# A change to a kernel

A Trainium2 kernel in raw Bass. Each change is traced through the code before it is run; then its result is given, and at the end why.

## The inputs

The reference program's inputs, by name, type and shape:

~~~text
L0_attn_x: float32 [8, 512, 256]
L0_attn_w_gate: float32 [256, 4]
L0_attn_w_q: float32 [256, 128]
L0_attn_w_k: float32 [4, 256, 128]
L0_attn_w_v: float32 [4, 256, 256]
L0_attn_w_gk1: float32 [4, 256, 16]
L0_attn_w_gk2: float32 [4, 16, 128]
L0_attn_b_gk: float32 [4, 128]
L0_attn_w_ks: float32 [256, 128]
L0_attn_w_vs: float32 [256, 256]
L0_attn_w_gk1s: float32 [256, 16]
L0_attn_w_gk2s: float32 [16, 128]
L0_attn_b_gks: float32 [128]
L0_attn_w_g: float32 [256, 256]
L0_attn_w_o: float32 [256, 256]
L0_attn_norm_w: float32 [64]
L0_ffn_Ws: float32 [256, 8]
L0_ffn_bs: float32 [8]
L0_ffn_W1: float32 [8, 256, 1024]
L0_ffn_b1: float32 [8, 1024]
L0_ffn_W2: float32 [8, 1024, 256]
L0_ffn_b2: float32 [8, 256]
~~~

## The kernel

This version passes the check below. Parts that the changes do not touch are left out, as marked.

~~~python
from contextlib import ExitStack
import concourse.bass as bass
from concourse import mybir
F32 = mybir.dt.float32
F32R = mybir.dt.float32r
BF16 = mybir.dt.bfloat16
I32 = mybir.dt.int32
U32 = mybir.dt.uint32
I8 = mybir.dt.int8
ALU = mybir.AluOpType
ACT = mybir.ActivationFunctionType
AX = mybir.AxisListType.X
NB, S0, D = 8, 512, 256
NT = NB * S0
NM, NH = 4, 4
CAP = 256
EPS = 1e-5
RW = 468
WQ, WG, WK, WV, WO, WN = 0, 212, 468, 1108, 2388, 2644
NE, FF = 8, 1024
OZ = NM * CAP
QSCALE = 32.0 ** -0.5
class Lane:
    def __init__(self, eng, sem):
        self.eng, self.sem, self.n, self.seen = eng, sem, 0, {}
    def wait(self, *tokens):
        for t in tokens:
            if t is not None and self.seen.get(t[0].name, 0) < t[1]:
                self.eng.wait_ge(t[0], t[1])
                self.seen[t[0].name] = t[1]
    def mark(self, ins):
        self.n += 1
        ins.then_inc(self.sem, 1)
        return self.sem, self.n
class Chan:
    def __init__(self, sem):
        self.sem, self.n = sem, 0
    def mark(self, ins):
        self.n += 16
        ins.then_inc(self.sem, 16)
        return self.sem, self.n
ORDER = "xgbkdpt"
def build(nc: bass.Bass, x, w_gate, w_q, w_k, w_v, w_gk1, w_gk2, b_gk, w_ks, w_vs, w_gk1s, w_gk2s, b_gks,
          w_g, w_o, norm_w, Ws, bs, W1, b1, W2, b2, out, lim32=1280.0, lim64=2048.0):
    with ExitStack() as ctx:
        scope = [ctx]
        def sb(name, shape, dt=F32):
            return scope[-1].enter_context(nc.sbuf_tensor(name, shape, dt))
        def sem(name):
            return ctx.enter_context(nc.semaphore(name))
        PE = Lane(nc.tensor, sem("s_pe"))
        V = Lane(nc.vector, sem("s_v"))
        A = Lane(nc.scalar, sem("s_a"))
        G = Lane(nc.gpsimd, sem("s_g"))
        SP = Lane(nc.sync, sem("s_sp"))
        pe, v, a, g, sp = nc.tensor, nc.vector, nc.scalar, nc.gpsimd, nc.sync
        rows_d = [nc.dram_tensor(f"rows_d{b}", (S0 + 1, RW), F32, kind="Internal").ap() for b in range(NB)]
        o_d = [nc.dram_tensor(f"o_d{b}", (OZ + 1, D), F32, kind="Internal").ap() for b in range(NB)]
        xn2_d = nc.dram_tensor("xn2_d", (NT, D + NE), F32, kind="Internal").ap()
        out_f = out.rearrange("b s d -> (b s) d")
        TX, TQ, KZ, VB, AB, OB, UT, PF = [
            ctx.enter_context(nc.psum_tensor(n, [128, 512], F32))
            for n in ("TX", "TQ", "KZ", "VB", "AB", "OB", "UT", "PF")]
        ident = sb("ident", [128, 128])
        Pr = sb("Pr", [128, NE, 32])
        krow = sb("krow", [128, 8, 3])
        prow = sb("prow", [128, 8, 3])
        sgn = sb("sgn", [128, 3])
        cthr = sb("cthr", [128, 3])
        blk1 = sb("blk1", [128, 128], BF16)
        blkS = sb("blkS", [128, 128], BF16)
        triS = sb("triS", [128, 128], BF16)
        difM = sb("difM", [128, 128], BF16)
        ic128 = sb("ic128", [128, 128], BF16)
        slot = sb("slot", [128, 32])
        n128 = sb("n128", [128, 32])
        gcol = sb("gcol", [128, 1])
        b1c = sb("b1c", [128, NE, 8])
        scope.append(ctx.enter_context(ExitStack()))
        epsc = sb("epsc", [128, 1])
        zrow = sb("zrow", [1, RW])
        sufU = sb("sufU", [128, 128], BF16)
        ones_b = sb("ones_b", [128, 128], BF16)
        ones_f = sb("ones_f", [128, 128])
        iota_s = sb("iota_s", [128, CAP], BF16)
        idv = sb("idv", [128, 2, 4], BF16)
        ltm = sb("ltm", [128, 4, 4, 4])
        scm = sb("scm", [128, 256])
        rsm = sb("rsm", [128, 16])
        moff = sb("moff", [128, 16])
        amask = sb("amask", [128, 4, 4, 32], I8)
        bdm = sb("bdm", [128, 4, 64])
        wh = sb("wh", [128, 2, WN], F32R)
        wl = sb("wl", [128, 2, WN], F32R)
        w2 = sb("w2", [128, 5, 128])
# ... lines 96 to 98 left out
        c_w = [Chan(sem(f"c_w{i}")) for i in range(8)]
        c_x = [Chan(sem(f"c_x{i}")) for i in range(3)]
        c_r = [Chan(sem(f"c_r{i}")) for i in range(2)]
        c_z = Chan(sem("c_z"))
        a.preload_act_table_set("natural_log_exp_and_others")
        tk = {}
        t0 = G.mark(g.memset(ident[:, :], 0.0))
        tk["eps"] = G.mark(g.memset(epsc[:, :], EPS))
        t1 = G.mark(g.memset(ones_b[:, :], 1.0))
        t2 = G.mark(g.memset(ones_f[:, :], 1.0))
        t3 = G.mark(g.memset(zrow[:, :], 0.0))
        t4 = G.mark(g.memset(w2[:, :, :], 0.0))
        tk["w2z"] = t4
        t5 = G.mark(g.memset(amask[:, :, :, :], 1))
        t6 = G.mark(g.memset(ltm[:, :, :, :], 1.0))
        t7 = G.mark(g.memset(scm[:, :], 1.0))
        t8 = G.mark(g.memset(rsm[:, :], 1.0))
        t8 = G.mark(g.memset(blk1[:, :], 1.0))
        t8 = G.mark(g.memset(difM[:, :], 0.0))
        t8 = G.mark(g.memset(gcol[:, :], 256.0))
        g.memset(sgn[:, 0:2], 1.0)
        g.memset(sgn[:, 2:3], -1.0)
        g.memset(cthr[:, 0:2], 512.0)
        g.memset(cthr[:, 2:3], -3072.0)
        for r in range(8):
            step = float(1 << (14 if r == 0 else 14 - 2 * r))
            for c in range(3):
                k = c + 1 if r else 1
                g.memset(krow[:, r, c:c + 1], step * (1 if c < 2 else -1))
                t8 = G.mark(g.memset(prow[:, r, c:c + 1], (k * step - 0.5) * (1 if c < 2 else -1)))
        G.wait(t8)
        g.affine_select(out=ident[:, :], in_=ident[:, :], compare_op=ALU.not_equal, fill=1.0, base=0,
                        pattern=[[-1, 128]], channel_multiplier=1)
        G.wait(t8)
        g.affine_select(out=sufU[:, :], in_=ones_b[:, :], compare_op=ALU.is_ge, fill=0.0, base=0,
                        pattern=[[-1, 128]], channel_multiplier=1)
        g.affine_select(out=amask[:, :, :, :], in_=amask[:, :, :, :], compare_op=ALU.is_ge, fill=0.0, base=0,
                        pattern=[[32, 4], [0, 4], [1, 32]], channel_multiplier=-1)
        t9 = G.mark(g.affine_select(out=bdm[:, :, :], in_=ones_f[:, :].rearrange("p (a c) -> p a c", a=2)[:, 0:1, :].to_broadcast([128, 4, 64]),
                                    compare_op=ALU.is_ge, fill=0.0, base=0,
                                    pattern=[[-32, 4], [0, 64]], channel_multiplier=1))
        v3 = "p (a c) -> p a c"
        t10 = G.mark(g.affine_select(out=blk1[:, :].rearrange(v3, c=16), in_=blk1[:, :].rearrange(v3, c=16), compare_op=ALU.is_ge,
                                     fill=0.0, base=0, pattern=[[-16, 8], [0, 16]], channel_multiplier=1))
        G.wait(t9, t10)
        t10 = G.mark(g.affine_select(out=blk1[:, :].rearrange(v3, c=16), in_=blk1[:, :].rearrange(v3, c=16), compare_op=ALU.is_ge,
                                     fill=0.0, base=15, pattern=[[16, 8], [0, 16]], channel_multiplier=-1))
        g.affine_select(out=triS[:, :], in_=ones_b[:, :], compare_op=ALU.is_gt, fill=0.0, base=0,
                        pattern=[[1, 128]], channel_multiplier=-1)
        t11 = G.mark(g.affine_select(out=difM[:, :], in_=difM[:, :], compare_op=ALU.not_equal, fill=1.0, base=0,
                                     pattern=[[-1, 128]], channel_multiplier=1))
        G.wait(t10, t11)
        g.affine_select(out=blkS[:, :], in_=blk1[:, :], compare_op=ALU.is_gt, fill=0.0, base=0,
                        pattern=[[1, 128]], channel_multiplier=-1)
        g.affine_select(out=difM[:, :], in_=difM[:, :], compare_op=ALU.not_equal, fill=-1.0, base=1,
                        pattern=[[-1, 128]], channel_multiplier=1)
        g.iota(ic128[:, :], pattern=[[1, 128]], base=0, channel_multiplier=0, allow_small_or_imprecise_dtypes=True)
        g.iota(slot[:, :], pattern=[[128, 32]], base=0, channel_multiplier=1, allow_small_or_imprecise_dtypes=True)
        g.iota(n128[:, :], pattern=[[-128, 32]], base=0, channel_multiplier=0, allow_small_or_imprecise_dtypes=True)
        for e in range(NE):
            t12 = G.mark(g.affine_select(out=gcol[:, :], in_=gcol[:, :], compare_op=ALU.not_equal,
                                         fill=0.0 if e == 0 else 256.0 - 4096.0, base=-16 * e, pattern=[[0, 1]],
                                         channel_multiplier=1))
            G.wait(t12)
        g.affine_select(out=bdm[:, :, :], in_=bdm[:, :, :], compare_op=ALU.is_ge, fill=0.0, base=31,
                        pattern=[[32, 4], [0, 64]], channel_multiplier=-1)
        g.affine_select(out=ltm[:, :, :, :], in_=ltm[:, :, :, :], compare_op=ALU.is_gt, fill=0.0, base=0,
                        pattern=[[0, 4], [1, 4], [-1, 4]], channel_multiplier=0)
        g.affine_select(out=scm[:, :], in_=scm[:, :], compare_op=ALU.is_gt, fill=0.0, base=0,
                        pattern=[[0, 2], [1, 128]], channel_multiplier=0)
        g.affine_select(out=rsm[:, :], in_=rsm[:, :], compare_op=ALU.is_gt, fill=0.0, base=0,
                        pattern=[[0, 4], [1, 4]], channel_multiplier=0)
        g.iota(iota_s[:, :], pattern=[[1, CAP]], base=0, channel_multiplier=0, allow_small_or_imprecise_dtypes=True)
        g.iota(idv[:, 0, :], pattern=[[0, 4]], base=0, channel_multiplier=1, allow_small_or_imprecise_dtypes=True)
        g.iota(idv[:, 1, :], pattern=[[128, 4]], base=-S0, channel_multiplier=0, allow_small_or_imprecise_dtypes=True)
        tk["const"] = G.mark(g.iota(moff[:, :], pattern=[[0, 4], [CAP, 4]], base=0, channel_multiplier=0,
                                    allow_small_or_imprecise_dtypes=True))
        tk["ident"] = tk["const"]
        SP.wait(t3)
        for b in range(NB):
            c_z.mark(sp.dma_start(rows_d[b][S0:S0 + 1, :], zrow[:, :]))
            tk["z"] = c_z.mark(sp.dma_start(o_d[b][OZ:OZ + 1, :], zrow[:, 0:D]))
        xs = [sb(f"xs{i}", [128, 4, D]) for i in range(3)]
        rows = sb("rows", [128, 4, RW])
        xTh = sb("xTh", [128, 2, 512], F32R)
# ... lines 184 to 209 left out
        idx = [sb(f"idx{i}", [128, 8], U32) for i in range(2)]
        XG = [sb(f"XG{i}", [128, 2, RW]) for i in range(2)]
# ... lines 212 to 214 left out
        hT = sb("hT", [128, 256])
# ... lines 216 to 224 left out
        qb = [sb(f"qb{i}", [128, 2, 4, 4, 32]) for i in range(2)]
        qh = [sb(f"qh{i}", [128, 2, 128]) for i in range(2)]
        vs = [sb(f"vs{i}", [128, 2, 256]) for i in range(2)]
        At = [sb(f"At{i}", [128, 4, 4, 32]) for i in range(2)]
# ... lines 229 to 238 left out
        c_o = [Chan(sem(f"c_o{i}")) for i in range(2)]
        free = {k: [] for k in ("TX", "TQ", "KZ", "VB", "OB", "UT")}
        free["AB"] = [V.mark(v.memset(AB[:, :], 0.0))]
        for i in range(2):
            G.mark(g.memset(At[i][:, :, :, :], 0.0))
            G.mark(g.memset(qb[i][:, :, :, :, :], 0.0))
        tmz = G.mark(g.memset(hT[:, :], 0.0))
        G.wait(tmz)
        tmz = G.mark(g.affine_select(out=hT[:, :], in_=hT[:, :], compare_op=ALU.not_equal, fill=-1.0, base=-16,
                                     pattern=[[0, 256]], channel_multiplier=1))
        scope.append(ctx.enter_context(ExitStack()))
        wraw = sb("wraw", [128, 2, WN])
        raw = wraw[:, :, :]
        b1r = sb("b1r", [64, 128])
        def load_x(b):
            while b >= 3 and ("xs_free", b) not in tk:
                yield "held"
            SP.wait(*tk.get(("xs_free", b), []))
            tk["x", b] = c_x[b % 3].mark(sp.dma_start(xs[b % 3][:, :, :], x[b].rearrange("(j p) d -> p j d", p=128)))
            yield
# ... lines 259 to 265 left out
        a.dma_start(raw[:, :, 208:212], w_gate.rearrange(kt, p=128)).then_inc(c_w[0].sem, 16)
        sp.dma_start(raw[:, :, 212:468], w_g.rearrange(kt, p=128)).then_inc(c_w[0].sem, 16)
        tk["wA"] = (c_w[0].sem, 16 * 6)
        sp.dma_start(raw[:, :, WK + 512:WK + 640], w_ks.rearrange(kt, p=128)).then_inc(c_w[1].sem, 16)
        sp.dma_start(raw[:, :, WV + 1024:WV + 1280], w_vs.rearrange(kt, p=128)).then_inc(c_w[1].sem, 16)
        tk["wS"] = (c_w[1].sem, 32)
        for k in range(2):
# ... lines 273 to 282 left out
        tk["w2"] = (c_w[3].sem, 64)
# ... lines 284 to 290 left out
        tk["ws"] = (c_w[5].sem, 32)
        def split(name, c0, c1, eng_hi, eng_lo, *after):
            eng_hi.wait(*after)
            if eng_hi is A:
                th = A.mark(a.activation(wh[:, :, c0:c1], raw[:, :, c0:c1], ACT.Copy))
            else:
                th = eng_hi.mark(eng_hi.eng.tensor_copy(wh[:, :, c0:c1], raw[:, :, c0:c1]))
            eng_lo.wait(th, *after)
            tk[name] = eng_lo.mark(eng_lo.eng.tensor_tensor(wl[:, :, c0:c1], raw[:, :, c0:c1],
                                                            wh[:, :, c0:c1].bitcast(F32), ALU.subtract))
# ... lines 301 to 305 left out
        def take(bank):
            while held[bank]:
                yield "held"
            held[bank] = True
        def give(bank, *tokens):
            free[bank], held[bank] = list(tokens), False
        def need(*keys):
            while any(k not in tk for k in keys):
                yield "held"
        def past(depth, name, i):
            return [(name, i)] if i >= depth else []
        def run_all(gen):
            for _ in gen:
                pass
        def proj(b):
# ... lines 321 to 387 left out
                tk["sg", b, jj] = G.mark(g.tensor_tensor(sg[s3][:, 2 * jj:2 * jj + 2, :], gcl[:, :, :], sgt[:, :, :], ALU.mult))
                tk["gcl_free",] = [tk["sg", b, jj]]
                yield
            SP.wait(tk["rows", b, 3], *tk.get(("rows_free", b), []))
            tk["rowsd", b] = c_r[b % 2].mark(sp.dma_start(
                rows_d[b][0:S0, :].rearrange("(j p) d -> p j d", p=128), rows[:, :, :]))
        def route(b):
            s2, s3 = b % 2, b % 3
            L = rows[:, :, 464:468]
            rd = tk.get(("route_free",), [])
            V.wait(tk["rows", b, 3], tk["const"], *rd)
            Lm = L.unsqueeze(3).to_broadcast([128, 4, 4, 4])
            Lj = L.unsqueeze(2).to_broadcast([128, 4, 4, 4])
# ... lines 401 to 418 left out
            yield from take("PF")
            PE.wait(tsb, tk["const"], *free["PF"])
            pe.matmul(PF[:, 0:16], sufU[:, :], selb[:, :], start=True, stop=False, skip_group_check=True)
            for d in range(1, 4):
# ... lines 423 to 458 left out
            tk["route", b] = V.mark(v.tensor_scalar(ridx[s3][:, :, :], wk2[s3][:, 0, :, :], float(OZ), None, ALU.add))
# ... lines 460 to 487 left out
            tk["idx", b] = V.mark(v.scalar_tensor_tensor(idx[s2][:, :].unsqueeze(2), sv[:, :, 0:1], float(S0), sv[:, :, 1:2],
                                                         ALU.add, ALU.add))
            tk["route_free",] = [tk["idx", b], tk["route", b]]
        tk["zeroed"] = tmz
        def prep():
            split("WS1", WK + 512, WK + 640, A, V, tk["wS"])
            split("WS2", WV + 1024, WV + 1280, A, V, tk["wS"])
            yield
            for u in range(NM):
                split(("WK", u), WK + 128 * u, WK + 128 * u + 128, A, V, tk["wM"])
                split(("WV", u), WV + 256 * u, WV + 256 * u + 256, A, V, tk["wM"])
                yield
            tk["WM"] = tk["WV", NM - 1]
            V.wait(tk["wO"])
            t = V.mark(v.tensor_scalar(raw[:, :, WO:WN], raw[:, :, WO:WN], nwc[:, 0:1], None, ALU.mult))
            split("WO", WO, WN, A, V, t)
            yield
            yield from take("PF")
            PE.wait(tb1, tk["ident"], *free["PF"])
            t = PE.mark(pe.transpose(PF[:, 0:64], b1r[:, :], ident[0:64, 0:64]))
            V.wait(t)
            tk["b1c"] = V.mark(v.tensor_copy(b1c[:, :, :].rearrange("p e f -> p (e f)"), PF[:, 0:64]))
            give("PF", tk["b1c"])
        SLOTS = [(b, u, h) for b in range(NB) for u, h in ((4, 0), (4, 1), (0, 0), (1, 0), (2, 0), (3, 0))]
        def gather(n):
# ... lines 513 to 515 left out
            mi = 4 * b + u
            s = mi % 2
            yield from need(("idx", b), ("rowsd", b), *past(2, "XG_free", mi))
            G.wait(tk["idx", b], tk["rowsd", b], tk["z"], *tk.get(("XG_free", mi), []))
            for h in range(2):
                t = c_g[s].mark(g.indirect_dma_start(
                    out=XG[s][:, h, :], out_offset=None, in_=rows_d[b][:, :],
# ... lines 523 to 527 left out
        def decays(n, general=False):
# ... lines 529 to 536 left out
            else:
                xh, xl = gTh[mi % 2], gTl[mi % 2]
                src = [XG[mi % 2][:, t, :] for t in range(2)]
                ready, hc = [tk["XG", mi]], 384 + 16 * u
            PE.wait(tk["ident"], *ready, *free["TQ"])
            for t in range(2):
                pe.transpose(TQ[:, 128 * t:128 * t + 128], src[t][:, 256:384], ident[:, :])
# ... lines 544 to 554 left out
                t2 = PE.mark(ins)
                tk["XG_free", mi + 2] = [t2]
            yield
            A.wait(t, tk["zeroed"], *tk.get(("hT_free",), []))
            th = A.mark(a.activation(hT[0:16, :], TQ[0:16, 256:512], ACT.Copy, scale=-1.0))
            A.wait(*tk.get(("qT_free", n), []))
            tk["q", n] = A.mark(a.activation(qT[s][:, :], TQ[:, 0:256], ACT.Copy))
            if not shared:
                A.wait(t2, *tk.get(("gT_free", mi), []))
                txv = TX[:, :].rearrange("p (k n) -> p k n", k=2)
                tx = A.mark(a.activation(xh[:, :, :], txv, ACT.Copy))
            yield
            PE.wait(tk["q", n], tk["w2"])
            tz = PE.mark(pe.matmul(TQ[:, 256:512], w2[:, u, :], hT[:, :], start=True, stop=True))
            tk["hT_free",] = [tz]
            if not shared:
                V.wait(tx, *tk.get(("gT_free", mi), []))
                tk["xT", n] = V.mark(v.tensor_tensor(xl[:, :, :], txv, xh[:, :, :].bitcast(F32), ALU.subtract))
                give("TX", tk["xT", n])
# ... lines 574 to 580 left out
            A.wait(t)
            t = A.mark(a.activation(spx[:, :], spx[:, :], ACT.Ln, bias=1.0))
            yield
            V.wait(t, tk["const"], *tk.get(("Cc_free",), []))
            t = V.mark(v.scalar_tensor_tensor(sps[:, :], TQ[:, 256:512], 0.0, spx[:, :], ALU.max, ALU.add))
            free["TQ"] = tk["spx_free",] = [t]
            V.wait(t)
# ... lines 588 to 609 left out
        def keys(n, general=False):
# ... lines 611 to 643 left out
            tqb = tqg = tqh
            yield
            if not general:
                yield from need(*past(2, "qb_free", n))
                V.wait(tkk, tk["Eq", n])
                for t in range(2):
                    tkk = V.mark(v.tensor_scalar(kb[s][:, t, 64:128], kb[s][:, t, 0:64], Eq[s][:, t, 63:64],
                                                 Eq[s][:, t, 127:128], ALU.mult, ALU.mult))
                V.wait(tk["q", n], *tk.get(("qb_free", n), []))
                G.wait(tk["Eq", n], *tk.get(("qb_free", n), []))
                for h in range(4):
                    r = slice(32 * h, 32 * h + 32)
                    L = G if h == 0 else V
# ... lines 657 to 685 left out
        def levels(n):
            s = n % 2
            kv = kb[s][:, :, :].rearrange("p t n -> p (t n)")[:, 0:256]
            qr = qb[0][:, :, :, :, :].rearrange("p t a h n -> p t (a h n)").rearrange("p t (h n) -> p t h n", h=4)
            for lv in range(9):
                L = 1 << min(lv, 6)
                PE.wait(tk["k", n], tk["qh", n])
                V.wait(tk["k", n], tk["qh", n], *tk.get(("lv",), []))
                if lv != 7:
                    w = 128 if lv == 8 else 2 * L
                    r = 127 if lv == 8 else L - 1
                    cv = Cc[:, :, :].rearrange("p t (a n) -> p (t a) n", n=w)
                    dv = Dd[:, :, :].rearrange("p t (a n) -> p (t a) n", n=w)
                    t = V.mark(v.tensor_tensor(dv, cv, cv[:, :, r:r + 1].to_broadcast([128, 256 // w, w]), ALU.subtract))
                    A.wait(t)
                    t = A.mark(a.activation(Dd[:, :, :], Dd[:, :, :], ACT.Abs))
                    A.wait(t)
                    t = A.mark(a.activation(Ek[0][:, :, :], Dd[:, :, :], ACT.Exp, scale=-1.0 / 16))
                    V.wait(t)
                    ev = Ek[0][:, :, :].rearrange("p t n -> p (t n)")
                    tkl = V.mark(v.tensor_tensor(kl[:, :], kv, ev, ALU.mult))
                    if lv == 8:
                        break
                for h in range(4):
                    r = slice(32 * h, 32 * h + 32)
                    qv = qT[s][r, :].rearrange("p (t n) -> p t n", t=2)
                    if lv == 7:
                        tqb = V.mark(v.tensor_copy(qr[r, :, h, :], qv))
                    else:
                        tqb = V.mark(v.tensor_tensor(qr[r, :, h, :], qv, Ek[0][r, :, :], ALU.mult))
                for t in range(2):
                    PE.wait(tqb, *free["AB"])
                    lhs = kv if lv == 7 else kl[:, :]
                    ta = PE.mark(pe.matmul(AB[:, :], lhs[:, 128 * t:128 * t + 128], qr[:, t, :, :], start=True, stop=True))
                    V.wait(ta, *tk.get(("At_free", t), []))
                    tat = V.mark(v.copy_predicated(At[t][:, :, :, :].rearrange("p h a n -> p h (a n)"),
                                                   lvm[:, lv:lv + 1, :].to_broadcast([128, 4, 128]),
                                                   AB[:, :].rearrange("p (h n) -> p h n", h=4)))
                    free["AB"] = [tat]
                tk["lv",] = [tat]
            tk["kl", n] = tkl
            tk["At", n, 0] = tk["At", n, 1] = tat
            tk["Cc_free",] = [tkl]
            tk["spx_free",] = [tkl]
            yield
        def back(n, general=False):
# ... lines 732 to 734 left out
            comes = shared and half == 1
            on = 2 if shared and half == 0 else 1
            bd = bdm[:, :, :].rearrange("p h n -> p (h n)")
            yield from need(("k", n))
            if general:
                yield from levels(n)
            def scores(t):
                PE.wait(tk["k", n], *tk["qb", n], *free["AB"])
                for c in range(4):
                    m0, m = (0, 32 * c + 32) if c < 2 else (64, 32 * c + 32)
                    ins = pe.matmul(AB[0:m, 128 * c:128 * c + 128], kb[s][:, t, m0:m0 + m], qb[s][:, t, c, :, :],
                                    start=True, stop=True)
                return PE.mark(ins)
            def causal(t, ta):
                V.wait(ta, *tk.get(("At_free", t), []))
                tk["At", n, t] = V.mark(v.copy_predicated(At[t][:, :, :, :].rearrange("p h a n -> p a h n"), amask[:, :, :, :],
                                                          AB[:, :].rearrange("p (a h n) -> p a h n", a=4, h=4)))
                free["AB"] = [tk["At", n, t]]
            def outputs(t, S_in):
                PE.wait(tk["At", n, t], tk["v", n], tk["qh", n], *(free["OB"] if t == 0 else []))
                oc = 256 * t
                if S_in is not None:
# ... lines 757 to 790 left out
                tk["qb_free", n + 2] = [ta]
            yield
            Si = state["i"]
            V.wait(tu, tk["qh", n])
            for t in range(on):
                eu, eg = 1.0 if general else ge[s][:, 0, t:t + 1], ge[s][:, 1, t:t + 1]
                So, Sp = (Si + t + 1) % 3, (Si + t) % 3
# ... lines 798 to 855 left out
        def tail(b):
            s2, s3 = b % 2, b % 3
            def fetch(jj, k):
                G.wait(tk["route", b], *[tk["od", b, u] for u in range(4)], *tk.get(("Rg_free", jj), []))
                for i in range(2):
                    tk["Rg", jj] = c_rg[jj].mark(g.indirect_dma_start(
                        out=Rg[jj][:, i, k, :], out_offset=None, in_=o_d[b][:, :],
                        in_offset=bass.IndirectOffsetOnAxis(ap=ridx[s3][:, k, 2 * jj + i:2 * jj + i + 1], axis=0)))
            yield from need(("route", b), ("osh", b, 1), *[("od", b, u) for u in range(4)], "WO", "b1c")
            for L in (G, V, A):
                L.wait(tk["WO"], tk["b1c"])
            for k in range(2):
                fetch(0, k)
# ... lines 869 to 1008 left out
            tk["Lr_free",] = [t]
            SP.wait(t)
            td = c_n2[s2].mark(sp.dma_start(xn2_d[b * S0:(b + 1) * S0, :].rearrange("(j p) d -> p j d", p=128),
                                            xr[s2][:, :, :]))
# ... lines 1013 to 1021 left out
        def judge():
            v.memset(lims[:, 0:1], lim32)
            t = V.mark(v.memset(lims[:, 1:2], lim64))
            V.wait(t, tk["Ce"])
            td0 = V.mark(v.tensor_copy(dif[:, :, :, 0:1], Ce[:, :, :, 0:1]))
            td1 = V.mark(v.tensor_tensor(dif[:, :, :, 1:4], Ce[:, :, :, 1:4], Ce[:, :, :, 0:3], ALU.subtract))
            V.wait(td0, td1)
            t = V.mark(v.tensor_tensor(Ce[:, :, :, 3:4], Ce[:, :, :, 3:4], Ce[:, :, :, 1:2], ALU.subtract))
            v.tensor_reduce(mxc[:, 0:1], dif[:, :, :, :].rearrange("p n t a -> p (n t a)"), AX, ALU.max)
            V.wait(t)
            t = V.mark(v.tensor_reduce(mxc[:, 1:2], Ce[:, :, :, 1:4:2].rearrange("p n t a -> p (n t) a"), mybir.AxisListType.XY, ALU.max))
            V.wait(t)
            t = V.mark(v.tensor_tensor(mxc[:, :], mxc[:, :], lims[:, :], ALU.is_gt))
            yield
            yield from take("KZ")
            PE.wait(t, *free["KZ"])
            for c in range(2):
                ins = pe.matmul(KZ[0:1, 0:1], ones_f[:, 0:1], mxc[:, c:c + 1], start=c == 0, stop=c == 1)
            t = PE.mark(ins)
            yield
            V.wait(t)
            tk["flag"] = V.mark(v.tensor_copy(flag[:, :], KZ[0:1, 0:1]))
            give("KZ", tk["flag"])
            yield
        n_all = range(6 * NB)
        streams = {
            "g": [gather(n) for n in n_all],
            "d": [decays(n) for n in n_all] + [judge()],
            "k": [keys(n) for n in n_all],
            "b": [back(n) for n in n_all],
            "p": [proj(0), prep(), route(0)] + [f(b) for b in range(1, NB) for f in (proj, route)],
            "t": [tail(b) for b in range(NB)],
            "x": [load_x(b) for b in range(1, NB)]}
        def step(todo):
            while todo:
                r = next(todo[0], "end")
                if r != "end":
                    return r != "held"
                todo.pop(0)
            return False
# ... lines 1062 to 1064 left out
        def settle():
            for L in (PE, V, A, G, SP):
                L.wait(tk["prob", NB - 1], *[tk["xn2d", r] for r in range(2)], *tk["x1_free", 0], *tk["x1_free", 1],
                       *[(X.sem, X.n) for X in (PE, V, A, G)])
        settle()
        for L in (PE, V, A, G, SP):
            L.wait(tk["flag"])
        rv = nc.values_load(flag[0:1, 0:1], min_val=0, max_val=256)
        with nc.If(rv != 0):
            keep = ("ident", "const", "WA", "WS2", "WM", "WO", "w2", "ws", "z", "zeroed", "eps", "b1c")
            for key in [x for x in tk if x not in keep and x[0] != "WV"]:
                del tk[key]
            for key in free:
                free[key] = []
            G.mark(g.memset(qb[0][:, :, :, :, :], 0.0))
            for lv in range(8):
                if lv == 7:
                    continue
                L = 1 << lv
# ... lines 1084 to 1110 left out
        PE, V, A, G, SP = [Lane(L.eng, sem(f"s2_{k}")) for k, L in zip(("pe", "v", "a", "g", "sp"), (PE, V, A, G, SP))]
        scope.pop().close()
        ctx.enter_context(nc.allow_low_precision(reason="integers up to 256"))
        PT = sb("PT", [128, 256])
# ... lines 1115 to 1126 left out
        base = sb("base", [128, 3])
# ... lines 1128 to 1140 left out
        XE = [sb(f"XE{i}", [128, 4, D + NE]) for i in range(2)]
# ... lines 1142 to 1157 left out
        def load_w(e):
            s = e % 2
            SP.wait(*fr.get(("Wr", e), []))
            c_W[s].mark(sp.dma_start(Wr[s][:, 0:2048].rearrange("p (k f) -> p k f", k=2), W1[e].rearrange("(k p) f -> p k f", p=128)))
            fr["Wd", e] = c_W[s].mark(sp.dma_start(Wr[s][:, 2048:4096].rearrange("p (f d) -> p f d", d=256),
                                                   W2[e].rearrange("(f p) d -> p f d", p=128)))
# ... lines 1164 to 1167 left out
        t1 = V.mark(v.memset(onesr[:, :], 1.0))
# ... lines 1169 to 1177 left out
        t2 = V.mark(v.tensor_copy(keyH[:, :], kint[:, :]))
# ... lines 1179 to 1227 left out
        t1 = V.mark(v.tensor_scalar(gtm[:, :], keyL[:, :], cur[0][:, 0:1], None, ALU.is_gt, ALU.add, accum_out=cnt[:, 0:1]))
        t2 = V.mark(v.tensor_scalar(eqm[:, :], keyL[:, :], cur[0][:, 0:1], None, ALU.is_equal, ALU.add, accum_out=cnt[:, 1:2]))
        PE.wait(t2)
        pe.matmul(KZ[:, 0:1], blk1[:, :], cnt[:, 0:1], start=True, stop=False, skip_group_check=True)
        t3 = PE.mark(pe.matmul(KZ[:, 0:1], blkS[:, :], cnt[:, 1:2], start=False, stop=True, skip_group_check=True))
        V.wait(t2)
        t4 = V.mark(v.tensor_tensor_scan(rnk[:, :], onesr[:, :], eqm[:, :], 0.0, op0=ALU.mult, op1=ALU.add))
# ... lines 1235 to 1246 left out
        t1 = V.mark(v.tensor_copy(cpre[:, :], KZ[:, 0:1]))
        t2 = V.mark(v.tensor_copy(rhsD[:, 0:256], KZ[:, 256:512]))
        v.tensor_tensor(rhsD[:, 256:257], csel[:, 255:256], KZ[:, 511:512], ALU.subtract)
        t3 = V.mark(v.tensor_copy(rhsD[:, 257:258], gcol[:, :]))
        V.wait(t1)
        t4 = V.mark(v.tensor_scalar(thr[:, :], n128[:, :], cpre[:, 0:1], None, ALU.add))
# ... lines 1253 to 1272 left out
        def gather2(e):
            for k in range(4):
                G.wait(fr["idx", e, k], *(fr.get(("XE", e), []) if k == 0 else []))
                fr["XEd", e, k] = c_e[k].mark(g.indirect_dma_start(
                    out=XE[e % 2][:, k, :], out_offset=None, in_=xn2_d[:, :],
                    in_offset=bass.IndirectOffsetOnAxis(ap=idx2[e % 3][:, k:k + 1], axis=0)))
            yield
# ... lines 1280 to 1297 left out
        def split_w(e):
            s, r = e % 3, e % 2
            for c in range(0, 4096, 512):
                A.wait(fr["Wd", e], *fr.get(("W", e), []))
                th = A.mark(a.activation(Wh[s][:, c:c + 512], Wr[r][:, c:c + 512], ACT.Copy))
                G.wait(th, fr["Wd", e])
                fr["Ws", e] = G.mark(g.tensor_tensor(Wl[s][:, c:c + 512], Wr[r][:, c:c + 512],
                                                     Wh[s][:, c:c + 512].bitcast(F32), ALU.subtract))
                fr["Wr", e + 2] = [fr["Ws", e]]
                yield
        HB = [KZ, VB]
        YB = [[AB, OB], [UT, PF]]
        LAG = 2
# ... lines 1311 to 1403 left out
_INS = ['L0_attn_x', 'L0_attn_w_gate', 'L0_attn_w_q', 'L0_attn_w_k', 'L0_attn_w_v', 'L0_attn_w_gk1', 'L0_attn_w_gk2',
# ... lines 1405 to 1407 left out
_OUTS = [((8, 512, 256), 'float32')]
def kernel(**inputs):
# ... lines 1410 to 1415 left out
    for name in _INS:
# ... lines 1417 to 1420 left out
        args.append(nc.dram_tensor(f"in_{name}_dram", a.shape, _mybir.dt.from_np(a.dtype), kind="ExternalInput").ap())
    for i, (shape, dtype) in enumerate(_OUTS):
        dt = _mybir.dt.from_np(_np.dtype(dtype))
        args.append(nc.dram_tensor(f"out_{i}_dram", shape, dt, kind="ExternalOutput").ap())
# ... lines 1425 to 1429 left out
~~~

## The check

Each version is built for the chip and then run in the instruction-level simulator with its race detector on. The run must end, and the outputs must be finite and agree with the reference within bounds. A version can fail by a data race, a semaphore race, a deadlock, NaN or inf, wrong values, a read of memory that it has not written, or a refusal by the build. The simulator fills memory that was never written with NaN and refuses most reads of bytes that still belong to an earlier tile.

## Change 1, to the kernel above

~~~diff
--- before.py
+++ after.py
@@ -99,85 +99,92 @@
         c_w = [Chan(sem(f"c_w{i}")) for i in range(8)]
         c_x = [Chan(sem(f"c_x{i}")) for i in range(3)]
         c_r = [Chan(sem(f"c_r{i}")) for i in range(2)]
-        c_z = Chan(sem("c_z"))
+        c_z = [Chan(sem(f"c_z{i}")) for i in range(2)]
         a.preload_act_table_set("natural_log_exp_and_others")
         tk = {}
-        t0 = G.mark(g.memset(ident[:, :], 0.0))
+        def pick(view, fill, op, base, pattern, mult=0):
+            return G.mark(g.affine_select(out=view, in_=view, compare_op=op, fill=fill, base=base, pattern=pattern,
+                                          channel_multiplier=mult))
+        t = G.mark(g.memset(ident[:, :], 0.0))
         tk["eps"] = G.mark(g.memset(epsc[:, :], EPS))
-        t1 = G.mark(g.memset(ones_b[:, :], 1.0))
-        t2 = G.mark(g.memset(ones_f[:, :], 1.0))
-        t3 = G.mark(g.memset(zrow[:, :], 0.0))
-        t4 = G.mark(g.memset(w2[:, :, :], 0.0))
-        tk["w2z"] = t4
-        t5 = G.mark(g.memset(amask[:, :, :, :], 1))
-        t6 = G.mark(g.memset(ltm[:, :, :, :], 1.0))
-        t7 = G.mark(g.memset(scm[:, :], 1.0))
-        t8 = G.mark(g.memset(rsm[:, :], 1.0))
-        t8 = G.mark(g.memset(blk1[:, :], 1.0))
-        t8 = G.mark(g.memset(difM[:, :], 0.0))
-        t8 = G.mark(g.memset(gcol[:, :], 256.0))
-        g.memset(sgn[:, 0:2], 1.0)
-        g.memset(sgn[:, 2:3], -1.0)
-        g.memset(cthr[:, 0:2], 512.0)
-        g.memset(cthr[:, 2:3], -3072.0)
-        for r in range(8):
-            step = float(1 << (14 if r == 0 else 14 - 2 * r))
-            for c in range(3):
-                k = c + 1 if r else 1
-                g.memset(krow[:, r, c:c + 1], step * (1 if c < 2 else -1))
-                t8 = G.mark(g.memset(prow[:, r, c:c + 1], (k * step - 0.5) * (1 if c < 2 else -1)))
-        G.wait(t8)
-        g.affine_select(out=ident[:, :], in_=ident[:, :], compare_op=ALU.not_equal, fill=1.0, base=0,
-                        pattern=[[-1, 128]], channel_multiplier=1)
-        G.wait(t8)
-        g.affine_select(out=sufU[:, :], in_=ones_b[:, :], compare_op=ALU.is_ge, fill=0.0, base=0,
-                        pattern=[[-1, 128]], channel_multiplier=1)
-        g.affine_select(out=amask[:, :, :, :], in_=amask[:, :, :, :], compare_op=ALU.is_ge, fill=0.0, base=0,
-                        pattern=[[32, 4], [0, 4], [1, 32]], channel_multiplier=-1)
-        t9 = G.mark(g.affine_select(out=bdm[:, :, :], in_=ones_f[:, :].rearrange("p (a c) -> p a c", a=2)[:, 0:1, :].to_broadcast([128, 4, 64]),
-                                    compare_op=ALU.is_ge, fill=0.0, base=0,
-                                    pattern=[[-32, 4], [0, 64]], channel_multiplier=1))
-        v3 = "p (a c) -> p a c"
-        t10 = G.mark(g.affine_select(out=blk1[:, :].rearrange(v3, c=16), in_=blk1[:, :].rearrange(v3, c=16), compare_op=ALU.is_ge,
-                                     fill=0.0, base=0, pattern=[[-16, 8], [0, 16]], channel_multiplier=1))
-        G.wait(t9, t10)
-        t10 = G.mark(g.affine_select(out=blk1[:, :].rearrange(v3, c=16), in_=blk1[:, :].rearrange(v3, c=16), compare_op=ALU.is_ge,
-                                     fill=0.0, base=15, pattern=[[16, 8], [0, 16]], channel_multiplier=-1))
-        g.affine_select(out=triS[:, :], in_=ones_b[:, :], compare_op=ALU.is_gt, fill=0.0, base=0,
-                        pattern=[[1, 128]], channel_multiplier=-1)
-        t11 = G.mark(g.affine_select(out=difM[:, :], in_=difM[:, :], compare_op=ALU.not_equal, fill=1.0, base=0,
-                                     pattern=[[-1, 128]], channel_multiplier=1))
-        G.wait(t10, t11)
-        g.affine_select(out=blkS[:, :], in_=blk1[:, :], compare_op=ALU.is_gt, fill=0.0, base=0,
-                        pattern=[[1, 128]], channel_multiplier=-1)
-        g.affine_select(out=difM[:, :], in_=difM[:, :], compare_op=ALU.not_equal, fill=-1.0, base=1,
-                        pattern=[[-1, 128]], channel_multiplier=1)
-        g.iota(ic128[:, :], pattern=[[1, 128]], base=0, channel_multiplier=0, allow_small_or_imprecise_dtypes=True)
-        g.iota(slot[:, :], pattern=[[128, 32]], base=0, channel_multiplier=1, allow_small_or_imprecise_dtypes=True)
-        g.iota(n128[:, :], pattern=[[-128, 32]], base=0, channel_multiplier=0, allow_small_or_imprecise_dtypes=True)
-        for e in range(NE):
-            t12 = G.mark(g.affine_select(out=gcol[:, :], in_=gcol[:, :], compare_op=ALU.not_equal,
-                                         fill=0.0 if e == 0 else 256.0 - 4096.0, base=-16 * e, pattern=[[0, 1]],
-                                         channel_multiplier=1))
-            G.wait(t12)
-        g.affine_select(out=bdm[:, :, :], in_=bdm[:, :, :], compare_op=ALU.is_ge, fill=0.0, base=31,
-                        pattern=[[32, 4], [0, 64]], channel_multiplier=-1)
-        g.affine_select(out=ltm[:, :, :, :], in_=ltm[:, :, :, :], compare_op=ALU.is_gt, fill=0.0, base=0,
-                        pattern=[[0, 4], [1, 4], [-1, 4]], channel_multiplier=0)
-        g.affine_select(out=scm[:, :], in_=scm[:, :], compare_op=ALU.is_gt, fill=0.0, base=0,
-                        pattern=[[0, 2], [1, 128]], channel_multiplier=0)
-        g.affine_select(out=rsm[:, :], in_=rsm[:, :], compare_op=ALU.is_gt, fill=0.0, base=0,
-                        pattern=[[0, 4], [1, 4]], channel_multiplier=0)
-        g.iota(iota_s[:, :], pattern=[[1, CAP]], base=0, channel_multiplier=0, allow_small_or_imprecise_dtypes=True)
-        g.iota(idv[:, 0, :], pattern=[[0, 4]], base=0, channel_multiplier=1, allow_small_or_imprecise_dtypes=True)
-        g.iota(idv[:, 1, :], pattern=[[128, 4]], base=-S0, channel_multiplier=0, allow_small_or_imprecise_dtypes=True)
-        tk["const"] = G.mark(g.iota(moff[:, :], pattern=[[0, 4], [CAP, 4]], base=0, channel_multiplier=0,
-                                    allow_small_or_imprecise_dtypes=True))
-        tk["ident"] = tk["const"]
-        SP.wait(t3)
-        for b in range(NB):
-            c_z.mark(sp.dma_start(rows_d[b][S0:S0 + 1, :], zrow[:, :]))
-            tk["z"] = c_z.mark(sp.dma_start(o_d[b][OZ:OZ + 1, :], zrow[:, 0:D]))
+        tk["w2z"] = G.mark(g.memset(w2[:, :, :], 0.0))
+        G.wait(t)
+        tk["ident"] = pick(ident[:, :], 1.0, ALU.not_equal, 0, [[-1, 128]], 1)
+        def constants():
+            t = G.mark(g.memset(zrow[:, :], 0.0))
+            tk["zrow"] = t
+            g.memset(scm[:, :], 1.0)
+            t = G.mark(g.memset(hT[:, :], 0.0))
+            G.wait(t)
+            pick(scm[:, :], 0.0, ALU.is_gt, 0, [[0, 2], [1, 128]])
+            tk["scm"] = pick(hT[:, :], -1.0, ALU.not_equal, -16, [[0, 256]], 1)
+            yield
+            g.memset(ones_b[:, :], 1.0)
+            g.memset(ltm[:, :, :, :], 1.0)
+            t = G.mark(g.memset(rsm[:, :], 1.0))
+            G.wait(t)
+            pick(rsm[:, :], 0.0, ALU.is_gt, 0, [[0, 4], [1, 4]])
+            pick(ltm[:, :, :, :], 0.0, ALU.is_gt, 0, [[0, 4], [1, 4], [-1, 4]])
+            g.affine_select(out=sufU[:, :], in_=ones_b[:, :], compare_op=ALU.is_ge, fill=0.0, base=0,
+                            pattern=[[-1, 128]], channel_multiplier=1)
+            g.iota(idv[:, 0, :], pattern=[[0, 4]], base=0, channel_multiplier=1, allow_small_or_imprecise_dtypes=True)
+            g.iota(idv[:, 1, :], pattern=[[128, 4]], base=-S0, channel_multiplier=0, allow_small_or_imprecise_dtypes=True)
+            g.iota(moff[:, :], pattern=[[0, 4], [CAP, 4]], base=0, channel_multiplier=0,
+                   allow_small_or_imprecise_dtypes=True)
+            tk["const"] = G.mark(g.iota(iota_s[:, :], pattern=[[1, CAP]], base=0, channel_multiplier=0,
+                                        allow_small_or_imprecise_dtypes=True))
+            yield
+            for i in range(2):
+                g.memset(qb[i][:, :, :, :, :], 0.0)
+                t = G.mark(g.memset(At[i][:, :, :, :], 0.0))
+            tk["zeroed"] = t
+            yield
+            g.memset(bdm[:, :, :], 1.0)
+            t = G.mark(g.memset(amask[:, :, :, :], 1))
+            G.wait(t)
+            t = pick(bdm[:, :, :], 0.0, ALU.is_ge, 0, [[-32, 4], [0, 64]], 1)
+            tk["amask"] = pick(amask[:, :, :, :], 0.0, ALU.is_ge, 0, [[32, 4], [0, 4], [1, 32]], -1)
+            G.wait(t)
+            tk["bdm"] = pick(bdm[:, :, :], 0.0, ALU.is_ge, 31, [[32, 4], [0, 64]], -1)
+            yield
+        def constants2():
+            g.memset(ones_f[:, :], 1.0)
+            g.memset(blk1[:, :], 1.0)
+            g.memset(difM[:, :], 0.0)
+            g.memset(sgn[:, 0:2], 1.0)
+            g.memset(sgn[:, 2:3], -1.0)
+            g.memset(cthr[:, 0:2], 512.0)
+            g.memset(cthr[:, 2:3], -3072.0)
+            t = G.mark(g.memset(gcol[:, :], 256.0))
+            G.wait(t)
+            blk = blk1[:, :].rearrange("p (a c) -> p a c", c=16)
+            t = pick(blk, 0.0, ALU.is_ge, 0, [[-16, 8], [0, 16]], 1)
+            G.wait(t)
+            t = pick(blk, 0.0, ALU.is_ge, 15, [[16, 8], [0, 16]], -1)
+            g.affine_select(out=triS[:, :], in_=ones_b[:, :], compare_op=ALU.is_gt, fill=0.0, base=0,
+                            pattern=[[1, 128]], channel_multiplier=-1)
+            t11 = pick(difM[:, :], 1.0, ALU.not_equal, 0, [[-1, 128]], 1)
+            G.wait(t, t11)
+            g.affine_select(out=blkS[:, :], in_=blk1[:, :], compare_op=ALU.is_gt, fill=0.0, base=0,
+                            pattern=[[1, 128]], channel_multiplier=-1)
+            pick(difM[:, :], -1.0, ALU.not_equal, 1, [[-1, 128]], 1)
+            yield
+            g.iota(ic128[:, :], pattern=[[1, 128]], base=0, channel_multiplier=0, allow_small_or_imprecise_dtypes=True)
+            g.iota(slot[:, :], pattern=[[128, 32]], base=0, channel_multiplier=1, allow_small_or_imprecise_dtypes=True)
+            g.iota(n128[:, :], pattern=[[-128, 32]], base=0, channel_multiplier=0, allow_small_or_imprecise_dtypes=True)
+            for e in range(NE):
+                t = pick(gcol[:, :], 0.0 if e == 0 else 256.0 - 4096.0, ALU.not_equal, -16 * e, [[0, 1]], 1)
+                G.wait(t)
+            yield
+            for r in range(8):
+                step = float(1 << (14 if r == 0 else 14 - 2 * r))
+                for c in range(3):
+                    k = c + 1 if r else 1
+                    g.memset(krow[:, r, c:c + 1], step * (1 if c < 2 else -1))
+                    t = G.mark(g.memset(prow[:, r, c:c + 1], (k * step - 0.5) * (1 if c < 2 else -1)))
+                if r % 2:
+                    yield
+            tk["const2"] = t
         xs = [sb(f"xs{i}", [128, 4, D]) for i in range(3)]
         rows = sb("rows", [128, 4, RW])
         xTh = sb("xTh", [128, 2, 512], F32R)
@@ -239,13 +246,6 @@
         c_o = [Chan(sem(f"c_o{i}")) for i in range(2)]
         free = {k: [] for k in ("TX", "TQ", "KZ", "VB", "OB", "UT")}
         free["AB"] = [V.mark(v.memset(AB[:, :], 0.0))]
-        for i in range(2):
-            G.mark(g.memset(At[i][:, :, :, :], 0.0))
-            G.mark(g.memset(qb[i][:, :, :, :, :], 0.0))
-        tmz = G.mark(g.memset(hT[:, :], 0.0))
-        G.wait(tmz)
-        tmz = G.mark(g.affine_select(out=hT[:, :], in_=hT[:, :], compare_op=ALU.not_equal, fill=-1.0, base=-16,
-                                     pattern=[[0, 256]], channel_multiplier=1))
         scope.append(ctx.enter_context(ExitStack()))
         wraw = sb("wraw", [128, 2, WN])
         raw = wraw[:, :, :]
@@ -388,11 +388,14 @@
                 tk["sg", b, jj] = G.mark(g.tensor_tensor(sg[s3][:, 2 * jj:2 * jj + 2, :], gcl[:, :, :], sgt[:, :, :], ALU.mult))
                 tk["gcl_free",] = [tk["sg", b, jj]]
                 yield
-            SP.wait(tk["rows", b, 3], *tk.get(("rows_free", b), []))
+            SP.wait(tk["rows", b, 3], tk["zrow"], *tk.get(("rows_free", b), []))
+            c_r[b % 2].mark(sp.dma_start(rows_d[b][S0:S0 + 1, :], zrow[:, :]))
+            tk["oz", b] = c_z[b % 2].mark(sp.dma_start(o_d[b][OZ:OZ + 1, :], zrow[:, 0:D]))
             tk["rowsd", b] = c_r[b % 2].mark(sp.dma_start(
                 rows_d[b][0:S0, :].rearrange("(j p) d -> p j d", p=128), rows[:, :, :]))
         def route(b):
             s2, s3 = b % 2, b % 3
+            yield from need("const")
             L = rows[:, :, 464:468]
             rd = tk.get(("route_free",), [])
             V.wait(tk["rows", b, 3], tk["const"], *rd)
@@ -488,7 +491,6 @@
             tk["idx", b] = V.mark(v.scalar_tensor_tensor(idx[s2][:, :].unsqueeze(2), sv[:, :, 0:1], float(S0), sv[:, :, 1:2],
                                                          ALU.add, ALU.add))
             tk["route_free",] = [tk["idx", b], tk["route", b]]
-        tk["zeroed"] = tmz
         def prep():
             split("WS1", WK + 512, WK + 640, A, V, tk["wS"])
             split("WS2", WV + 1024, WV + 1280, A, V, tk["wS"])
@@ -516,7 +518,7 @@
             mi = 4 * b + u
             s = mi % 2
             yield from need(("idx", b), ("rowsd", b), *past(2, "XG_free", mi))
-            G.wait(tk["idx", b], tk["rowsd", b], tk["z"], *tk.get(("XG_free", mi), []))
+            G.wait(tk["idx", b], tk["rowsd", b], *tk.get(("XG_free", mi), []))
             for h in range(2):
                 t = c_g[s].mark(g.indirect_dma_start(
                     out=XG[s][:, h, :], out_offset=None, in_=rows_d[b][:, :],
@@ -555,7 +557,7 @@
                 t2 = PE.mark(ins)
                 tk["XG_free", mi + 2] = [t2]
             yield
-            A.wait(t, tk["zeroed"], *tk.get(("hT_free",), []))
+            A.wait(t, tk["scm"], *tk.get(("hT_free",), []))
             th = A.mark(a.activation(hT[0:16, :], TQ[0:16, 256:512], ACT.Copy, scale=-1.0))
             A.wait(*tk.get(("qT_free", n), []))
             tk["q", n] = A.mark(a.activation(qT[s][:, :], TQ[:, 0:256], ACT.Copy))
@@ -581,7 +583,7 @@
             A.wait(t)
             t = A.mark(a.activation(spx[:, :], spx[:, :], ACT.Ln, bias=1.0))
             yield
-            V.wait(t, tk["const"], *tk.get(("Cc_free",), []))
+            V.wait(t, tk["scm"], *tk.get(("Cc_free",), []))
             t = V.mark(v.scalar_tensor_tensor(sps[:, :], TQ[:, 256:512], 0.0, spx[:, :], ALU.max, ALU.add))
             free["TQ"] = tk["spx_free",] = [t]
             V.wait(t)
@@ -644,12 +646,12 @@
             tqb = tqg = tqh
             yield
             if not general:
-                yield from need(*past(2, "qb_free", n))
+                yield from need("zeroed", *past(2, "qb_free", n))
                 V.wait(tkk, tk["Eq", n])
                 for t in range(2):
                     tkk = V.mark(v.tensor_scalar(kb[s][:, t, 64:128], kb[s][:, t, 0:64], Eq[s][:, t, 63:64],
                                                  Eq[s][:, t, 127:128], ALU.mult, ALU.mult))
-                V.wait(tk["q", n], *tk.get(("qb_free", n), []))
+                V.wait(tk["q", n], tk["zeroed"], *tk.get(("qb_free", n), []))
                 G.wait(tk["Eq", n], *tk.get(("qb_free", n), []))
                 for h in range(4):
                     r = slice(32 * h, 32 * h + 32)
@@ -735,7 +737,7 @@
             comes = shared and half == 1
             on = 2 if shared and half == 0 else 1
             bd = bdm[:, :, :].rearrange("p h n -> p (h n)")
-            yield from need(("k", n))
+            yield from need(("k", n), "bdm")
             if general:
                 yield from levels(n)
             def scores(t):
@@ -746,7 +748,7 @@
                                     start=True, stop=True)
                 return PE.mark(ins)
             def causal(t, ta):
-                V.wait(ta, *tk.get(("At_free", t), []))
+                V.wait(ta, tk["zeroed"], tk["amask"], *tk.get(("At_free", t), []))
                 tk["At", n, t] = V.mark(v.copy_predicated(At[t][:, :, :, :].rearrange("p h a n -> p a h n"), amask[:, :, :, :],
                                                           AB[:, :].rearrange("p (a h n) -> p a h n", a=4, h=4)))
                 free["AB"] = [tk["At", n, t]]
@@ -791,7 +793,7 @@
                 tk["qb_free", n + 2] = [ta]
             yield
             Si = state["i"]
-            V.wait(tu, tk["qh", n])
+            V.wait(tu, tk["qh", n], tk["bdm"])
             for t in range(on):
                 eu, eg = 1.0 if general else ge[s][:, 0, t:t + 1], ge[s][:, 1, t:t + 1]
                 So, Sp = (Si + t + 1) % 3, (Si + t) % 3
@@ -856,7 +858,7 @@
         def tail(b):
             s2, s3 = b % 2, b % 3
             def fetch(jj, k):
-                G.wait(tk["route", b], *[tk["od", b, u] for u in range(4)], *tk.get(("Rg_free", jj), []))
+                G.wait(tk["route", b], tk["oz", b], *[tk["od", b, u] for u in range(4)], *tk.get(("Rg_free", jj), []))
                 for i in range(2):
                     tk["Rg", jj] = c_rg[jj].mark(g.indirect_dma_start(
                         out=Rg[jj][:, i, k, :], out_offset=None, in_=o_d[b][:, :],
@@ -1022,6 +1024,8 @@
         def judge():
             v.memset(lims[:, 0:1], lim32)
             t = V.mark(v.memset(lims[:, 1:2], lim64))
+            yield from need("const2")
+            PE.wait(tk["const2"])
             V.wait(t, tk["Ce"])
             td0 = V.mark(v.tensor_copy(dif[:, :, :, 0:1], Ce[:, :, :, 0:1]))
             td1 = V.mark(v.tensor_tensor(dif[:, :, :, 1:4], Ce[:, :, :, 1:4], Ce[:, :, :, 0:3], ALU.subtract))
@@ -1049,8 +1053,8 @@
             "d": [decays(n) for n in n_all] + [judge()],
             "k": [keys(n) for n in n_all],
             "b": [back(n) for n in n_all],
-            "p": [proj(0), prep(), route(0)] + [f(b) for b in range(1, NB) for f in (proj, route)],
-            "t": [tail(b) for b in range(NB)],
+            "p": [constants(), proj(0), prep(), route(0)] + [f(b) for b in range(1, NB) for f in (proj, route)],
+            "t": [constants2()] + [tail(b) for b in range(NB)],
             "x": [load_x(b) for b in range(1, NB)]}
         def step(todo):
             while todo:
@@ -1071,7 +1075,7 @@
             L.wait(tk["flag"])
         rv = nc.values_load(flag[0:1, 0:1], min_val=0, max_val=256)
         with nc.If(rv != 0):
-            keep = ("ident", "const", "WA", "WS2", "WM", "WO", "w2", "ws", "z", "zeroed", "eps", "b1c")
+            keep = ("ident", "const", "const2", "zrow", "scm", "amask", "bdm", "WA", "WS2", "WM", "WO", "w2", "ws", "zeroed", "eps", "b1c")
             for key in [x for x in tk if x not in keep and x[0] != "WV"]:
                 del tk[key]
             for key in free:
~~~

### Trace

1. The diff, in order.
   - `c_z` becomes two channels.
   - `pick` wraps an in-place `affine_select` with a mark.
   - The eager constants shrink to `ident`, `epsc` and `w2`. The rest move into the generators `constants()` (`zrow`, `scm`, `hT`, `ones_b`, `ltm`, `rsm`, `sufU`, `idv`, `moff`, `iota_s`, `qb`, `At`, `bdm`, `amask`) and `constants2()` (`ones_f`, `blk1`, `difM`, `sgn`, `cthr`, `gcol`, `triS`, `blkS`, `ic128`, `slot`, `n128`, `krow`, `prow`).
   - The eager `At`/`qb`/`hT` block goes.
   - `proj` now writes the two zero rows, on `c_r[b % 2]` and `c_z[b % 2]`.
   - `route`, `keys`, `back` and `judge` gain `need` calls. `gather` loses `z`, `tail` gains `oz`, and `decays` waits on `scm`.
   - Stream p starts with `constants()`, stream t with `constants2()`, and `keep` is renamed to match.

2. Operands of `pick`. The eager case is `t = G.mark(g.memset(ident...))`, `G.wait(t)`, then the select with base 0, pattern `[[-1, 128]]`, multiplier 1, as before. All operands are in SBUF, which GpSimd can reach. `bdm` was built from `ones_f`; it is now set to 1.0 and cut by p - 32h >= 0, then by 31 + 32h - p >= 0, with `G.wait(t)` between. The values are unchanged.

3. Unmarked memsets before a marked one. `g.memset(scm...)` is unmarked; `hT` is marked and waited on, then `scm` is selected. Does a later mark cover the earlier write? The Trainium skill's page on the GPSIMD engine warns that consecutive Pool instructions are no barrier between cores, but that core k serves partitions 16k to 16k+15 of each. The mark on `hT` arrives when all eight cores have finished it, and each core takes its queue in order, so its share of `scm` came earlier. The same holds for `ones_b` and `ltm` ahead of `rsm`. This is covered.

4. Zero rows on `c_r`. For b = 0 the zero-row DMA takes `c_r[0]` to 16 and the rows DMA to 32; `tk["rowsd", 0]` is 32, the full sum of both. For b = 2 the token is 64. Could an increment of batch 2 satisfy the wait for 32? `rows` is a single buffer, so batch 1 has to write it after the batch-0 DMA has read it. The lines of `proj` that would hold that wait are left out. On the printed lines the token is the total of batch 0's two increments; with batch 1 held behind the batch-0 DMA, batch 2's increments come after them, so there is likely no fault.

5. Zero rows on `c_z`. `tk["oz", 0]` is 16 on `c_z[0]`, and `oz` of batch 2 is 32 on the same semaphore. G waits for 16 in `fetch` of `tail(0)`. Is the batch-2 DMA issued only after batch 0 has landed? The printed wait ahead of it is `SP.wait(tk["rows", 2, 3], tk["zrow"], ...)`, which does not name `oz`. The skill's DMA page warns that two DMAs in flight on one semaphore can fill each other's count. Whether a left-out wait ties `proj(2)` to `tail(0)` cannot be read here. This stays a possible semaphore race, dependent on unseen lines.

6. Renamed tokens. `hT` is waited on by A through `tk["scm"]`, whose mark is the `hT` select itself. V waits on `scm` before the scan mask; the select of `scm` precedes that mark. `causal` waits on `zeroed` and `amask`. `Si` work waits on `bdm`. `sufU`, `idv`, `moff`, `iota_s`, `rsm` and `ltm` precede the mark `const`. `judge` makes PE wait on `const2`, later than `ones_f`. `hT`, `qb` and `At` are allocated before any generator body runs. In the `If` branch, `keep` holds the new names; `oz` is deleted, and so is `rowsd`, so both depend on the same rerun of `proj`. The second phase follows `settle`, where every lane waits on G's full count. These close.

7. Order between the two generators. `constants()` issues, before its first `yield`, `zrow`, `scm` and `hT`. Only after that yield comes `g.memset(ones_b[:, :], 1.0)`. `constants2()` issues, before its own first `yield`, `ones_f` to `gcol`, the two `blk1` selects, and `g.affine_select(out=triS[:, :], in_=ones_b[:, :], ...)`. Who writes `ones_b` before that read? The eager `t1` memset of `ones_b` has been removed, so the only writer is the second chunk of `constants()`, and no `need` stands in `constants2()`.

8. Emission by hand. `step` runs one generator up to its next yield and returns. The driver is left out (lines 1062 to 1064); `ORDER = "xgbkdpt"` names each stream once. Taken as one step per stream per round:
   - First round: x issues a load. g is held on `("idx", 0)` and b on `("k", 0)`. p runs chunk 1 of `constants()` only. t runs chunk 1 of `constants2()`, including `triS`.
   - Second round: p issues the memset of `ones_b`.
   - Last: nothing rewrites `triS`.

   So the select enters G's queue one chunk ahead of the memset. If the driver instead restarted from x after each progress, p would finish `constants()` first and the read would be sound. The three lines are not printed, but an order string that ends in p, t, with yields placed for interleaving, fits the round reading better.

9. Could a wait or a race change the class? G's queue is in order, so no wait can bring a later memset ahead of the select. In the other direction, `G.wait(t, t11)` follows `triS`, and `t11` is marked after it, so the memset of `ones_b` comes after the read has finished: no two unordered accesses. `ones_b` is allocated once and holds nothing earlier, so the select takes never-written NaN bytes where the condition keeps the input (column above partition). The fault is therefore an unwritten read; NaN in `triS` would follow from it if the read itself were let through.

10. Other users of `ones_b`. `sufU` reads it in chunk 2 of `constants()`, after `G.wait(t)` on `rsm`, which is sound. `triS` is the lone exposed reader.

11. Weighing. Under round stepping the `triS` read of `ones_b` happens on every run and among the first Pool instructions, ahead of any `c_z` question. The `c_z` reuse is only possible, and later. The forecast is a failure by reading memory that was never written, with the doubt resting on the unprinted driver.

Verdict before the run: it reads memory that it has not written, or goes out of bounds (chance of passing: 27 in 100).

### Result

The version read memory that it had not written, or went out of bounds.

~~~text
RuntimeError: Attempt to read data for sbuf tensor ones_b (id: 24) accessed memory that's uninitialized
~~~

## Trying a fix

Step 7 of the trace found this fault. The message's `ones_b` is the tensor that the `triS` select in `constants2()` reads before its memset in the second chunk of `constants()`. A repair must put the write first whatever the unprinted driver does; the eager block does, and it also precedes `sufU`.

~~~diff
--- before.py
+++ after.py
@@ -108,4 +108,5 @@
         t = G.mark(g.memset(ident[:, :], 0.0))
         tk["eps"] = G.mark(g.memset(epsc[:, :], EPS))
+        g.memset(ones_b[:, :], 1.0)
         tk["w2z"] = G.mark(g.memset(w2[:, :, :], 0.0))
         G.wait(t)
@@ -120,5 +121,4 @@
             tk["scm"] = pick(hT[:, :], -1.0, ALU.not_equal, -16, [[0, 256]], 1)
             yield
-            g.memset(ones_b[:, :], 1.0)
             g.memset(ltm[:, :, :, :], 1.0)
             t = G.mark(g.memset(rsm[:, :], 1.0))
~~~

The memset now enters G's queue before either generator starts. The waits on the `rsm` mark and on the `blk1` select's mark come after it, so `sufU` and `triS` read finished ones. No space or count changes. The main risk is a fault hidden by this one: `oz` of batches 0 and 2 share `c_z[0]`, with no printed wait between them, and the left-out lines may not order them. Chance of passing: 70 in 100.

The patched version passed the check.

The pass bears out the cause: with the `ones_b` memset issued before either generator starts, no uninitialized read is left (the patched version was not run on a chip). The patch cures the fault. It gives up a small part of the change, since one memset is eager again. The pass also shows no race between the `oz` DMAs on `c_z[0]`.

## Why change 1 failed

On one in-order queue, a buffer's writer must be emitted before its reader, in the order in which the driver steps the generators; the rule comes from the code and the message. Before the change the eager `t1` memset stood ahead of every select.

A chip would be harmed too (not run): the Trainium skill gives GpSimd a strict FIFO queue, so the select would take whatever bytes SBUF held wherever the condition keeps the input, and `triS` would be wrong unless those bytes happened to be 1.0.

The trace in hindsight. Step 7 decided it, and step 8 put the two chunks in queue order. Step 8 rested on the left-out driver and a guess at round stepping; the result settles that `triS` was emitted first, since `sufU` follows the memset in its own chunk, but it does not prove round stepping.

Step 5's doubt about `c_z` reuse was not borne out: the failing run stopped earlier, but the patched version keeps those lines and passed the race detector. The reuse is safe if batch 2's increments are ordered after G's wait or after batch 0's increments; the printed lines show neither order, so it likely rests on left-out lines.

Step 6 holds for the waits that it lists, but its list omits `triS`, a `constants2()` product whose input had no earlier writer; step 7 supplied it.

To carry over. When eager constants move into interleaved generators, list for each generator the buffers it reads that another one writes, and check that the write is emitted before the first read: by a `need` on that writer's token, by an order that other `need` calls or the driver already fix, or by keeping that write ahead of both generators. A reader on another engine also needs a wait that covers the write, such as one on the writer's mark or on a later compute mark of the writer's engine; a reader on GpSimd itself, as here, needs such a wait or an explicit drain too.
